# Decoder layer: gated delta attention, MLP, cross-attention and routed experts

A Trainium2 kernel in raw Bass, and a series of changes to it. Each change is traced through the code, then its result is given.

The kernel runs a decoder layer as a chain of phases: `build_prepare`, `build_delta`, `build_mlp`, `build_cross`, `build_route` and `build_experts`, all working in one SBUF arena and one PSUM tensor of eight banks. Inside a phase each engine has its own instruction stream, and counted semaphores order every producer and consumer. `build_delta` pipelines 16 heads through `all_heads`: each `body` finishes head `h` (back) and starts head `f = h + 1` (front). `build_experts` does the same for 16 groups of four experts through `groups`, with weights held in a ring of four slots and activations in double buffers. `build_cross` loads one context matrix per batch into two buffers, `cb[0]` and `cb[1]`, each with its own load semaphore.

## The inputs

The reference program's inputs, by name, type and shape:

~~~text
x: float32 [8, 128, 256]
ctx_2048: float32 [8, 128, 256]
L0_attn_wq: float32 [256, 2048]
L0_attn_wk: float32 [256, 2048]
L0_attn_wv: float32 [256, 2048]
L0_attn_conv_q: float32 [4, 2048]
L0_attn_conv_k: float32 [4, 2048]
L0_attn_conv_v: float32 [4, 2048]
L0_attn_wfa: float32 [256, 128]
L0_attn_wfb: float32 [128, 16]
L0_attn_wb: float32 [256, 16]
L0_attn_wga: float32 [256, 128]
L0_attn_wgb: float32 [128, 2048]
L0_attn_a_log: float32 [16]
L0_attn_dt_bias: float32 [16]
L0_attn_o_norm_w: float32 [128]
L0_attn_wo: float32 [2048, 256]
L0_attn_ln1_w: float32 [256]
L0_attn_ln2_w: float32 [256]
L0_attn_w_gate: float32 [256, 1024]
L0_attn_w_up: float32 [256, 1024]
L0_attn_w_down: float32 [1024, 256]
L0_xattn_gamma: float32 []
L0_ffn_w_router: float32 [64, 256]
L0_ffn_w_gate: float32 [64, 256, 192]
L0_ffn_w_up: float32 [64, 256, 192]
L0_ffn_w_down: float32 [64, 192, 256]
L0_ffn_w_sh_gate: float32 [256, 192]
L0_ffn_w_sh_up: float32 [256, 192]
L0_ffn_w_sh_down: float32 [192, 256]
~~~

## The kernel

This version passes the check below. Parts that the changes do not touch are left out, as marked.

~~~python
from contextlib import ExitStack
import concourse.bass as bass
from concourse import mybir
ACT = mybir.ActivationFunctionType
ALU = mybir.AluOpType
F32 = mybir.dt.float32
BF16 = mybir.dt.bfloat16
U32 = mybir.dt.uint32
AX_X = mybir.AxisListType.X
P = 128
B = 8
D = 256
KD = D // P
TOK = B * P
H = 16
HALF = TOK // 2
LV = 6
I1 = 1024
NI = I1 // P
XH = 8
XD = P // XH
E = 64
K4 = 4
C = 32
SLOTS = E * C
I2 = 192
IH = I2 // 2
GRP = P // C
NG = E // GRP
RING = 4
QB = 32
NQ = P // QB
CONST = {}
# ... lines 34 to 38 left out
NCONST = _at
HT_CONV, HT_G, HT_SB, HT = 0, 12, 12 + B, 12 + 2 * B
def constant_table(np):
# ... lines 42 to 60 left out
    put("iota", np.arange(E)[None, :])
    put("evenodd", np.concatenate([(r // XD) % 2 == 0, (r // XD) % 2 == 1], axis=1))
    return t
def need(eng, sem, count):
    if not isinstance(count, int) or count > 0:
        eng.wait_ge(sem, count)
def clear_semaphores(nc, sems):
    numbers = sorted(s.num for s in sems)
    runs, start = [], 0
    for i in range(1, len(numbers) + 1):
        if i == len(numbers) or numbers[i] != numbers[i - 1] + 1:
            runs.append(range(numbers[start], numbers[i - 1] + 1))
            start = i
    with nc.Block() as block:
        @block.sync
        def _(sp):
            for run in runs:
                sp.sem_clear(run)
class Room:
    def __init__(self, arena, start):
        self.arena, self.at = arena, start
    def take(self, *shape):
        n = 1
        for s in shape:
            n *= s
        v = self.arena[:, self.at:self.at + n]
        self.at += n
        assert self.at <= self.arena.shape[1], self.at
        if len(shape) == 2:
            v = v.rearrange("p (a b) -> p a b", b=shape[1])
        elif len(shape) == 3:
            v = v.rearrange("p (a b c) -> p a b c", b=shape[1], c=shape[2])
        elif len(shape) == 4:
            v = v.rearrange("p (a b c d) -> p a b c d", b=shape[1], c=shape[2], d=shape[3])
        return v
def halves(v):
    return v.rearrange("p b t -> p (b t)")
def build_prepare(nc, a, fixed, room, ps):
# ... lines 99 to 107 left out
    dtb = room.take(H)
    ea = room.take(H)
    lowf = room.take(TOK)
    stats = room.take(B, 6)
    mv = room.take(B, 2)
    sm = room.take(6, B)
    spt, sp1, spr = room.take(B, H), room.take(B, H), room.take(B, H)
    sgm = room.take(B, H)
    cexp = room.take(4)
    consts, x0, hT, lowg, heads = fixed["consts"], fixed["x0"], fixed["hT"], fixed["lowg"], fixed["heads"]
    def const(name):
        return consts[:, CONST[name][0]:CONST[name][1]]
    hps = ps[:, 0:2 * TOK].rearrange("p (k n) -> p k n", k=KD)
    tps = ps[:, 4 * HALF:4 * HALF + 3 * 64].rearrange("p (j r) -> p j r", j=3)
    fps = ps[:, 5 * HALF:7 * HALF]
    gps = ps[:, 0:TOK]
    zps = ps[:, 7 * HALF:7 * HALF + 2 * B * H].rearrange("p (s b h) -> p s b h", s=2, b=B)
    made = []
    with ExitStack() as ctx:
        def sem(name):
            made.append(ctx.enter_context(nc.semaphore(name)))
            return made[-1]
        x_in, w_in, c_in = sem("x_in"), sem("w_in"), sem("c_in")
        stat_made, rstd_made, h_made = sem("stat_made"), sem("rstd_made"), sem("h_made")
        hT_done, hT_made, taps_done = sem("hT_done"), sem("hT_made"), sem("taps_done")
        taps_made, lowf_done, lowf_made, small_done = sem("taps_made"), sem("lowf_done"), sem("lowf_made"), sem("small_done")
        lowg_done, decay_in, decay_sp, ea_made = sem("lowg_done"), sem("decay_in"), sem("decay_sp"), sem("ea_made")
        beta_made, pool_step, vec_step, act_step = sem("beta_made"), sem("pool_step"), sem("vec_step"), sem("act_step")
        block = ctx.enter_context(nc.Block())
        @block.sync
        def _(sp):
            sp.dma_start(x_sb, a["x"].rearrange("b t d -> t b d")).then_inc(x_in, 16)
            sp.dma_start(consts, a["consts"]).then_inc(c_in, 16)
            for dst, src in ((wfa, a["wfa"]), (wga, a["wga"]), (wb, a["wb"])):
                sp.dma_start(dst, src.rearrange("(k p) n -> p k n", p=P)).then_inc(w_in, 16)
            sp.dma_start(wfb, a["wfb"]).then_inc(w_in, 16)
            for j, name in enumerate(("conv_q", "conv_k", "conv_v")):
                sp.dma_start(taps[0:64, j, :], a[name].rearrange("i (h c) -> (i h) c", c=P)).then_inc(w_in, 16)
            sp.dma_start(alog, a["a_log"].partition_broadcast(P)).then_inc(w_in, 16)
            sp.dma_start(dtb, a["dt_bias"].partition_broadcast(P)).then_inc(w_in, 16)
            with nc.allow_non_contiguous_dma(reason="256 single weights, feature on partition"):
                for k in range(KD):
                    sp.dma_start(ln1[:, k:k + 1], a["ln1_w"].rearrange("(k p o) -> k p o", p=P, o=1)[k]).then_inc(w_in, 16)
            sp.dma_start(fixed["onw"], a["o_norm_w"].rearrange("(p o) -> p o", o=1)).then_inc(w_in, 16)
        W_ALL = 16 * 12
        @block.vector
        def _(dve):
            dve.wait_ge(x_in, 16)
            for b in range(B):
                nc.vector.bn_stats(stats[:, b, :], x_sb[:, b, :]).then_inc(vec_step, 1)
            for b in range(B):
                dve.wait_ge(vec_step, b + 1)
                nc.vector.bn_aggr(mv[:, b, :], stats[:, b, :]).then_inc(stat_made, 1)
            dve.wait_ge(rstd_made, 2)
# ... lines 162 to 167 left out
            for j in range(3):
                nc.vector.tensor_copy(heads[:, :, 4 * j:4 * j + 4].rearrange("p h i -> p i h"),
                                      tps[:, j, :].rearrange("p (i h) -> p i h", i=4)).then_inc(taps_made, 1)
            dve.wait_ge(small_done, 1)
            nc.vector.tensor_tensor(spt, zps[:, 0], dtb.unsqueeze(1).broadcast_to([P, B, H]), ALU.add).then_inc(decay_in, 1)
            dve.wait_ge(decay_sp, 1)
            dve.wait_ge(act_step, 3)
            nc.vector.tensor_tensor(spt, sp1, spr, ALU.add).then_inc(vec_step, 1)
            dve.wait_ge(ea_made, 1)
            dve.wait_ge(vec_step, B + 1)
            nc.vector.scalar_tensor_tensor(heads[:, :, HT_G:HT_G + B].rearrange("p h b -> p b h"), spt, -1.0,
                                           ea.unsqueeze(1).broadcast_to([P, B, H]), ALU.mult, ALU.mult)
        @block.gpsimd
        def _(pool):
            nc.gpsimd.memset(cexp[:, 0:1], -0.5).then_inc(pool_step, 1)
            nc.gpsimd.memset(cexp[:, 1:2], 0.5).then_inc(pool_step, 1)
            nc.gpsimd.memset(fixed["mhalf"], -0.5).then_inc(pool_step, 1)
            pool.wait_ge(stat_made, B)
            pool.wait_ge(pool_step, 3)
            var = mv[:, :, 1]
            mh = cexp[:, 0:1].broadcast_to([P, B])
            nc.gpsimd.tensor_scalar(sm[:, 1, :], var, 1e-5, None, ALU.add).then_inc(pool_step, 1)
            pool.wait_ge(pool_step, 4)
            nc.gpsimd.tensor_tensor(sm[:, 0, :], sm[:, 1, :], mh, ALU.pow).then_inc(rstd_made, 1)
            pool.wait_ge(rstd_made, 1)
            nc.gpsimd.tensor_tensor(sm[:, 2, :], var, sm[:, 0, :], ALU.mult).then_inc(pool_step, 1)
            pool.wait_ge(pool_step, 5)
            nc.gpsimd.tensor_tensor(sm[:, 3, :], sm[:, 2, :], sm[:, 0, :], ALU.mult).then_inc(pool_step, 1)
            pool.wait_ge(pool_step, 6)
            nc.gpsimd.tensor_scalar(sm[:, 1, :], sm[:, 3, :], 1e-6, None, ALU.add).then_inc(pool_step, 1)
            pool.wait_ge(pool_step, 7)
            nc.gpsimd.tensor_tensor(sm[:, 5, :], sm[:, 1, :], mh, ALU.pow).then_inc(pool_step, 1)
            pool.wait_ge(pool_step, 8)
            nc.gpsimd.tensor_tensor(sm[:, 4, :], sm[:, 5, :], sm[:, 0, :], ALU.mult).then_inc(rstd_made, 1)
            pool.wait_ge(beta_made, 1)
            nc.gpsimd.tensor_tensor(heads[:, :, HT_SB:HT_SB + B].rearrange("p h b -> p b h"), sgm,
                                    cexp[:, 1:2].unsqueeze(1).broadcast_to([P, B, H]), ALU.pow)
        @block.scalar
        def _(act):
            act.wait_ge(w_in, W_ALL)
            nc.scalar.activation(ea, alog, ACT.Exp).then_inc(ea_made, 1)
            act.wait_ge(hT_done, 1)
            for k in range(KD):
                nc.scalar.activation(hT[:, k, :], hps[:, k, :], ACT.Copy, scale=ln1[:, k:k + 1]).then_inc(hT_made, 1)
            act.wait_ge(lowf_done, 1)
            nc.scalar.activation(lowf, fps, ACT.Copy).then_inc(lowf_made, 1)
            act.wait_ge(lowg_done, 1)
            nc.scalar.activation(lowg, gps, ACT.Copy)
            act.wait_ge(decay_in, 1)
            nc.scalar.activation(sgm, zps[:, 1], ACT.Sigmoid).then_inc(beta_made, 1)
            nc.scalar.activation(sp1, spt, ACT.Abs).then_inc(act_step, 1)
            act.wait_ge(act_step, 1)
            nc.scalar.activation(sp1, sp1, ACT.Exp, scale=-1.0).then_inc(act_step, 1)
            nc.scalar.activation(spr, spt, ACT.Relu).then_inc(act_step, 1)
            act.wait_ge(act_step, 2)
            nc.scalar.activation(sp1, sp1, ACT.Ln, bias=1.0).then_inc(decay_sp, 1)
        @block.tensor
        def _(pe):
            pe.wait_ge(c_in, 16)
            pe.wait_ge(w_in, W_ALL)
            ident = const("ident")
            for j in range(3):
# ... lines 230 to 243 left out
            for b in range(B):
                for k in range(KD):
                    nc.tensor.matmul(zps[:, 1, b, :], hT[:, k, b * P:(b + 1) * P], wb[:, k, :],
                                     start=(k == 0), stop=(k == KD - 1))
                last = nc.tensor.matmul(zps[:, 0, b, :], lowf[:, b * P:(b + 1) * P], wfb, start=True, stop=True)
            last.then_inc(small_done, 1)
    return made
def build_delta(nc, a, fixed, room, ps):
    consts, hT, lowg, heads, o_all = fixed["consts"], fixed["hT"], fixed["lowg"], fixed["heads"], fixed["o_all"]
    onw, mhalf = fixed["onw"], fixed["mhalf"]
    def const(name):
        return consts[:, CONST[name][0]:CONST[name][1]]
    ident, incl, ones = const("ident"), const("incl"), const("ones")
# ... lines 257 to 293 left out
    def four(v):
        return v.rearrange("p b (q j) -> p b q j", q=NQ)
    def over_b(v, n):
        return v.unsqueeze(1).broadcast_to([P, B, n])
    def pattern(name):
        return const(name).rearrange("p (q j) -> p q j", q=NQ).unsqueeze(1).broadcast_to([P, B, NQ, QB])
    made = []
    with ExitStack() as ctx:
        def sem(name):
            made.append(ctx.enter_context(nc.semaphore(name)))
            return made[-1]
        w_in = sem("head_w_in")
        small_made = sem("small_made")
        proj_done = [sem(f"{n}_proj_done") for n in ("q", "k", "v", "gate")]
        tap0_made = [sem(f"{n}_tap0_made") for n in "qkv"]
        conv_made = [sem(f"{n}_conv_made") for n in "qkv"]
        silu_made = [sem(f"{n}_silu_made") for n in ("q", "k", "v", "gate")]
# ... lines 311 to 319 left out
        w_done, w_made, r_made, xr_done, u_made = sem("w_done"), sem("w_made"), sem("r_made"), sem("xr_done"), sem("u_made")
        o_done, og_made, osq_made, osum_done, osum_made = sem("o_done"), sem("og_made"), sem("osq_made"), sem("osum_done"), sem("osum_made")
        ro_made, rorep_done, head_made, pool_step = sem("ro_made"), sem("rorep_done"), sem("head_made"), sem("norm_step")
        block = ctx.enter_context(nc.Block())
        def all_heads(eng, body):
            body(-1, 1, False, True)
            with eng.Fori(0, (H - 2) // 2) as i:
                body(i * 2, 0, True, True)
                body(i * 2 + 1, 1, True, True)
            body(H - 2, 0, True, True)
            body(H - 1, 1, True, False)
        @block.sync
        def _(sp):
            def body(f):
                need(sp, proj_done[3], f)
                sp.nop(nofuse=True)
                for j, name in enumerate(("wq", "wk", "wv")):
                    sp.dma_start(wqkv[:, j], a[name].rearrange("(k p) (h c) -> h p k c", p=P, c=P)[f]).then_inc(w_in, 16)
                sp.dma_start(wg, a["wgb"].rearrange("p (h c) -> h p c", c=P)[f]).then_inc(w_in, 16)
            body(0)
            with sp.Fori(1, H) as f:
                body(f)
        @block.tensor
        def _(pe):
# ... lines 344 to 358 left out
            def body(h, par, back, front):
# ... lines 360 to 449 left out
                if back:
                    pe.wait_ge(u_made, h + 1)
                    each(pd, lambda b: u[:, b, :], lambda b: pt[par][:, b, :], o_done)
                    pe.wait_ge(osq_made, h + 1)
                    for b in range(B):
                        last = nc.tensor.matmul(osum_ps[:, b:b + 1], osq[:, b, :], ones[:, 0:1], start=True, stop=True)
# ... lines 456 to 461 left out
        def _(act):
            def tap0(j, f):
# ... lines 464 to 466 left out
                nc.scalar.activation(halves(conv[j]), halves((pa, pb, pa)[j]), ACT.Copy,
                                     scale=small[:, 4 * j + 3:4 * j + 4]).then_inc(tap0_made[j], 1)
            def silu(j, f):
                act.wait_ge(conv_made[j], 3 * f + 3)
# ... lines 471 to 475 left out
            def body(h, par, back, front):
# ... lines 477 to 499 left out
                if front:
                    act.wait_ge(diff_done, f + 1)
                    need(act, pt_made, f)
                    nc.scalar.activation(halves(dec), halves(pa), ACT.Exp).then_inc(exp_made, 1)
                if back:
                    act.wait_ge(cx_done, LV * h + LV)
                    nc.scalar.activation(halves(rr), halves(pd), ACT.Copy).then_inc(r_made, 1)
                    act.wait_ge(o_done, h + 1)
                    nc.scalar.activation(halves(osq), halves(pd), ACT.Square).then_inc(osq_made, 1)
            all_heads(act, body)
        @block.vector
        def _(dve):
            def tap(j, f, shift):
# ... lines 513 to 516 left out
                nc.vector.scalar_tensor_tensor(conv[j][:, :, shift:], (pa, pb, pa)[j][:, :, :P - shift],
                                               small[:, 4 * j + 3 - shift:4 * j + 4 - shift], conv[j][:, :, shift:],
                                               ALU.mult, ALU.add).then_inc(conv_made[j], 1)
            def body(h, par, back, front):
                f = h + 1
# ... lines 522 to 577 left out
                if back:
# ... lines 579 to 581 left out
                    dve.wait_ge(zdiag_made, h + 1)
                    nc.vector.tensor_tensor(halves(z6), halves(z6), halves(t5), ALU.add).then_inc(z6_made, 1)
                if front:
                    dve.wait_ge(sums_done, f + 1)
# ... lines 586 to 595 left out
                        dve.wait_ge(cmask_made, LV * (f - 1))
                        dve.wait_ge(ltc_made, f - 1)
                    nc.vector.tensor_tensor(halves(lt[fpar]), halves(pa), halves(dec), ALU.mult).then_inc(lt_made, 1)
                    dve.wait_ge(qk_done, f + 1)
                    nc.vector.tensor_tensor(halves(pt[fpar]), halves(pb), halves(dec), ALU.mult).then_inc(pt_made, 1)
                if back:
                    dve.wait_ge(osq_made, h + 1)
                    nc.vector.scalar_tensor_tensor(halves(og), halves(pd), onw, halves(gates[par]),
                                                   ALU.mult, ALU.mult).then_inc(og_made, 1)
                    dve.wait_ge(osum_done, h + 1)
                    nc.vector.tensor_copy(o_sum, osum_ps).then_inc(osum_made, 1)
                    dve.wait_ge(rorep_done, h + 1)
                    nc.vector.tensor_tensor(o_all[:, h, :], halves(og), halves(pd), ALU.mult).then_inc(head_made, 1)
            all_heads(dve, body)
        @block.gpsimd
        def _(pool):
            mh = mhalf.broadcast_to([P, 2 * B])
            steps = [0]
            def body(h, par, back, front):
# ... lines 615 to 643 left out
                if front:
# ... lines 645 to 647 left out
                    pool.nop(nofuse=True)
                    nc.gpsimd.tensor_scalar(pw[:, 0, :], qk_sum, 1e-6, None, ALU.add).then_inc(pool_step, 1)
                    pool.wait_ge(pool_step, n + 1)
                    nc.gpsimd.tensor_tensor(pw[:, 1, :], pw[:, 0, :], mh, ALU.pow).then_inc(pool_step, 1)
                    pool.wait_ge(pool_step, n + 2)
                    nc.gpsimd.tensor_tensor(rk, pw[:, 1, 0:B], small[:, HT_SB:HT_SB + B], ALU.mult).then_inc(rk_made, 1)
                    nc.gpsimd.tensor_scalar(rq[fpar][:, 0, :], pw[:, 1, B:2 * B], float(P) ** -0.5, None, ALU.mult).then_inc(pool_step, 1)
                    pool.wait_ge(pool_step, n + 3)
                    nc.gpsimd.tensor_tensor(rq[fpar][:, 1, :], rq[fpar][:, 0, :], rq[fpar][:, 0, :], ALU.mult).then_inc(pool_step, 1)
                    pool.wait_ge(exp_made, f + 1)
                    nc.gpsimd.tensor_tensor(dec, dec, over_b(incl, P), ALU.mult).then_inc(dec_made, 1)
                if back:
                    pool.wait_ge(osum_made, h + 1)
                    need(pool, rorep_done, h)
                    pool.wait_ge(pool_step, 4 * h + 4)
                    nc.gpsimd.tensor_tensor(pw[:, 2, 0:B], o_sum, rq[par][:, 1, :], ALU.mult).then_inc(norm_o, 1)
                    pool.wait_ge(norm_o, 3 * h + 1)
                    pool.nop(nofuse=True)
                    nc.gpsimd.tensor_scalar(pw[:, 3, 0:B], pw[:, 2, 0:B], 1.0 / P, 1e-6, ALU.mult, ALU.add).then_inc(norm_o, 1)
                    pool.wait_ge(norm_o, 3 * h + 2)
                    nc.gpsimd.tensor_tensor(pw[:, 4, 0:B], pw[:, 3, 0:B], mh[:, 0:B], ALU.pow).then_inc(norm_o, 1)
                    pool.wait_ge(norm_o, 3 * h + 3)
                    nc.gpsimd.tensor_tensor(ro, pw[:, 4, 0:B], rq[par][:, 0, :], ALU.mult).then_inc(ro_made, 1)
            norm_o = sem("onorm_step")
            all_heads(pool, body)
    return made
def build_mlp(nc, a, fixed, room, ps):
    consts, x0, o_all, x1 = fixed["consts"], fixed["x0"], fixed["o_all"], fixed["x1"]
    ident = consts[:, CONST["ident"][0]:CONST["ident"][1]]
    wo = room.take(H, D)
    w_gate = room.take(KD, I1)
    w_up = room.take(KD, I1)
# ... lines 680 to 690 left out
    with ExitStack() as ctx:
        def sem(name):
            return ctx.enter_context(nc.semaphore(name))
# ... lines 694 to 700 left out
        def _(sp):
            for part in range(4):
                sp.dma_start(wo[:, 4 * part:4 * part + 4, :],
                             a["wo"].rearrange("(h c) n -> c h n", c=P)[:, 4 * part:4 * part + 4, :]).then_inc(wo_in, 16)
            sp.dma_start(w_gate, a["w_gate"].rearrange("(k p) n -> p k n", p=P)).then_inc(w_in, 16)
            sp.dma_start(w_up, a["w_up"].rearrange("(k p) n -> p k n", p=P)).then_inc(w_in, 16)
            sp.dma_start(w_down, a["w_down"].rearrange("(c p) n -> p c n", p=P)).then_inc(w_in, 16)
            sp.dma_start(xr, a["x"].rearrange("b t d -> t b d")).then_inc(x_in, 16)
            with nc.allow_non_contiguous_dma(reason="256 single weights, feature on partition"):
                for k in range(KD):
                    sp.dma_start(ln2[:, k:k + 1], a["ln2_w"].rearrange("(k p o) -> k p o", p=P, o=1)[k]).then_inc(x_in, 16)
# ... lines 712 to 752 left out
        def _(dve):
            for b in range(B):
                if b % 2 == 0:
                    dve.wait_ge(oproj_done, b // 2 + 1)
                nc.vector.tensor_tensor(xa[:, b, :], x0[:, b, :], tok_cols(b), ALU.add).then_inc(xa_made, 1)
            dve.wait_ge(rms_made, 1)
            for b in range(B):
                nc.vector.tensor_scalar(h2[:, b, :], xa[:, b, :], rms[:, b:b + 1], None, ALU.mult).then_inc(h2_made, 1)
            for c in range(NI):
                dve.wait_ge(sg_made, c + 1)
                dve.wait_ge(up_done, c + 1)
                nc.vector.tensor_tensor(mT[:, c, :], sg[c % 2], up_ps(c), ALU.mult).then_inc(m_made, 1)
            dve.wait_ge(xr_made, 1)
            for b in range(0, B, 2):
                dve.wait_ge(down_done, b // 2 + 1)
                nc.vector.tensor_tensor(x1[:, b:b + 2, :].rearrange("p b d -> p (b d)"),
                                        xr[:, b:b + 2, :].rearrange("p b d -> p (b d)"), ps[:, b * D:(b + 2) * D], ALU.add)
        @block.scalar
        def _(act):
            for b in range(B):
                act.wait_ge(xa_made, b + 1)
                if b:
                    act.wait_ge(ms_made, b)
                nc.scalar.activation(sqr, xa[:, b, :], ACT.Square, accum_out=ms[:, b:b + 1]).then_inc(ms_made, 1)
            act.wait_ge(x_in, 48)
            act.wait_ge(h2T_done, 1)
            for k in range(KD):
                nc.scalar.activation(h2T[:, k, :], hps[:, k, :], ACT.Copy, scale=ln2[:, k:k + 1]).then_inc(h2T_made, 1)
            for c in range(NI):
                act.wait_ge(gate_done, c + 1)
                if c >= 2:
                    act.wait_ge(m_made, c - 1)
                nc.scalar.activation(sg[c % 2], gate_ps(c), ACT.Silu).then_inc(sg_made, 1)
        @block.gpsimd
        def _(pool):
            pool.wait_ge(ms_made, B)
            nc.gpsimd.tensor_scalar(tmp, ms, 1.0 / D, 1e-6, ALU.mult, ALU.add).then_inc(pool_step, 1)
            pool.wait_ge(pool_step, 1)
            nc.gpsimd.tensor_tensor(rms, tmp, fixed["mhalf"].broadcast_to([P, B]), ALU.pow).then_inc(rms_made, 1)
            pool.wait_ge(x_in, 48)
            nc.gpsimd.tensor_tensor(xr, xr, xa, ALU.add).then_inc(xr_made, 1)
def layernorm_stats(nc, dve, pool_like, x, stats, mv, done, step):
    for b in range(B):
# ... lines 796 to 807 left out
LOADS = 5 * 16
def build_cross(nc, a, fixed, room, ps, ring, ring_in):
# ... lines 810 to 812 left out
    NJ = XH // 2
# ... lines 814 to 826 left out
    def bank(i):
        return ps[:, i * HALF:(i + 1) * HALF]
    res_ps = bank(4)[:, 0:2 * XH * (XD + 1)].rearrange("p (q h c) -> p q h c", q=2, h=XH)
    cT_ps = bank(5)[:, 0:2 * P].rearrange("p (l h c) -> p l h c", l=2, h=XH)
    rT_ps = bank(6)[:, 0:D]
    NU = NJ * 2
    with ExitStack() as ctx:
        def sem(name):
            return ctx.enter_context(nc.semaphore(name))
        stat_step, stat_made, r_step, r_made, yq_made = sem("xstat_step"), sem("xstat_made"), sem("xr_step"), sem("xr_made"), sem("yq_made")
        gam_in, cb_in, yb_made, cm_made = sem("gam_in"), [sem(f"ctx_in{i}") for i in range(2)], sem("yb_made"), sem("cm_made")
        cT_done, cT_made, ones_made = sem("cT_done"), sem("cT_made"), sem("cT_ones_made")
        s_done, max_made, exp_made, pT_done, pT_made, res_done = sem("score_done"), sem("max_made"), sem("xexp_made"), sem("pT_done"), sem("pT_made"), sem("res_done")
        rec_made, ret_made, rT_done, x2_made = sem("rec_made"), sem("ret_made"), sem("rT_done"), sem("x2_made")
        block = ctx.enter_context(nc.Block())
        @block.sync
        def _(sp):
            sp.dma_start(gam, a["gamma"].partition_broadcast(P)).then_inc(gam_in, 16)
            def load(b, par):
                if not (isinstance(b, int) and b < 2):
                    sp.wait_ge(cm_made, 2 * b - 2)
                    sp.nop(nofuse=True)
                    sp.wait_ge(cT_done, b - 1)
                    sp.nop(nofuse=True)
                sp.dma_start(cb[par], a["ctx"][b]).then_inc(cb_in[par], 16)
            load(0, 0)
            load(1, 1)
            for g in range(RING):
                expert_loads(sp, a, ring, g, g, ring_in[g])
            with sp.Fori(1, B // 2) as i:
                load(i * 2, 0)
                load(i * 2 + 1, 1)
        @block.gpsimd
        def _(pool):
            for par in range(2):
                nc.gpsimd.memset(cT[par][:, :, :, XD:XD + 1], 1.0).then_inc(ones_made, 1)
            pool.wait_ge(stat_made, B)
            nc.gpsimd.tensor_scalar(r1, mv[:, :, 1], 1e-5, None, ALU.add).then_inc(r_step, 1)
            pool.wait_ge(r_step, 1)
            nc.gpsimd.tensor_tensor(r2, r1, mhalf.broadcast_to([P, B]), ALU.pow).then_inc(r_step, 1)
            pool.wait_ge(r_step, 2)
            nc.gpsimd.tensor_scalar(r3, r2, XD ** -0.5, None, ALU.mult).then_inc(r_made, 1)
            def body(b, par):
                need(pool, s_done, 0)
                if not (isinstance(b, int) and b < 2):
                    pool.wait_ge(s_done, NU * b - NU)
                pool.wait_ge(yq_made, B)
                pool.nop(nofuse=True)
                nc.gpsimd.tensor_copy(yb[par], yq[:, b, :]).then_inc(yb_made, 1)
                pool.wait_ge(cb_in[par], 16 * turn(b, 2))
                pool.nop(nofuse=True)
                for o in range(2):
                    nc.gpsimd.tensor_scalar(cm[par][:, o, :], cb[par], evenodd[:, o:o + 1], None, ALU.mult).then_inc(cm_made, 1)
            body(0, 0)
            body(1, 1)
            with pool.Fori(1, B // 2) as i:
                body(i * 2, 0)
                body(i * 2 + 1, 1)
        @block.tensor
        def _(pe):
            def scores(b, par, un):
                j, q = un // 2, un % 2
                need(pe, exp_made, NU * b + un - 1)
                s = slice(j * QB, (j + 1) * QB)
                nc.tensor.matmul(bank(un % 2), yb[par][s, q * P:(q + 1) * P], cm[par][s].rearrange("p o l -> p (o l)"),
                                 start=True, stop=True).then_inc(s_done, 1)
            def ctx_T(b, par):
                pe.wait_ge(cb_in[par], 16 * turn(b, 2))
                need(pe, cT_made, b)
                for l in range(2):
                    last = nc.tensor.transpose(bank(5)[:, l * P:(l + 1) * P], cb[par][:, l * P:(l + 1) * P], ident)
                last.then_inc(cT_done, 1)
            def transposes(b, un):
                pe.wait_ge(exp_made, NU * b + un + 1)
# ... lines 901 to 917 left out
            def body(b, par):
                ctx_T(b, par)
                pe.wait_ge(yb_made, b + 1)
                pe.wait_ge(cm_made, 2 * b + 2)
                scores(b, par, 0)
                scores(b, par, 1)
                for un in range(NU):
                    transposes(b, un)
                    if un + 2 < NU:
                        scores(b, par, un + 2)
                    if un:
                        values(b, par, un - 1)
                values(b, par, NU - 1)
                pe.wait_ge(ret_made, b + 1)
                need(pe, x2_made, b)
                for q in range(2):
                    last = nc.tensor.transpose(rT_ps[:, q * P:(q + 1) * P], ret[:, q].rearrange("p h c -> p (h c)"), ident)
                last.then_inc(rT_done, 1)
# ... lines 936 to 941 left out
        def _(dve):
# ... lines 943 to 945 left out
            for b in range(B):
                nc.vector.tensor_scalar(yq[:, b, :], x1[:, b, :], mv[:, b, 0:1], r3[:, b:b + 1],
                                        ALU.subtract, ALU.mult).then_inc(yq_made, 1)
            dve.wait_ge(gam_in, 16)
            def maxima(b, un):
                dve.wait_ge(s_done, NU * b + un + 1)
                need(dve, exp_made, NU * b + un - 1)
                nc.vector.tensor_reduce(nmax[:, un % 2, :], bank(un % 2).rearrange("p (o l) -> p o l", o=2), AX_X, ALU.max,
                                        negate=True).then_inc(max_made, 1)
            def copy_T(b, un):
                dve.wait_ge(pT_done, NU * b + un + 1)
                need(dve, res_done, NU * b + un - 1)
                nc.vector.tensor_copy(prT[un % 2].rearrange("p o l q -> p (o l q)"), bank(2 + un % 2)).then_inc(pT_made, 1)
            def body(b, par):
# ... lines 960 to 975 left out
                dve.wait_ge(rT_done, b + 1)
                nc.vector.scalar_tensor_tensor(x1[:, b, :], rT_ps, gam, x1[:, b, :], ALU.mult, ALU.add).then_inc(x2_made, 1)
            body(0, 0)
            body(1, 1)
# ... lines 980 to 983 left out
        def _(act):
            def body(b, par):
                for un in range(NU):
                    act.wait_ge(max_made, NU * b + un + 1)
                    need(act, pT_done, NU * b + un - 1)
                    for o in range(2):
                        last = nc.scalar.activation(pr[un % 2][:, o, :], bank(un % 2)[:, o * D:(o + 1) * D], ACT.Exp,
                                                    bias=nmax[:, un % 2, o:o + 1])
                    last.then_inc(exp_made, 1)
            body(0, 0)
            body(1, 1)
            with act.Fori(1, B // 2) as i:
                body(i * 2, 0)
                body(i * 2 + 1, 1)
def build_route(nc, a, fixed, room, ps, scratch):
    consts, x2, mhalf = fixed["consts"], fixed["x1"], fixed["mhalf"]
    def const(name):
        return consts[:, CONST[name][0]:CONST[name][1]]
# ... lines 1002 to 1023 left out
    with ExitStack() as ctx:
        def sem(name):
            return ctx.enter_context(nc.semaphore(name))
# ... lines 1027 to 1036 left out
        def _(sp):
            sp.dma_start(wr[0:E], a["w_router"]).then_inc(wr_in, 16)
# ... lines 1039 to 1064 left out
        def _(act):
            nc.scalar.activation(onesb, const("ones"), ACT.Copy).then_inc(cvt, 1)
            nc.scalar.activation(beforeb, const("before"), ACT.Copy).then_inc(cvt, 1)
            act.wait_ge(wrT_done, 1)
            nc.scalar.activation(wrT, wps, ACT.Copy).then_inc(wrT_made, 1)
            act.wait_ge(xfT_done, 1)
            for k in range(KD):
                nc.scalar.activation(xfT[:, k, :], hps[:, k, :], ACT.Copy).then_inc(xfT_made, 1)
            act.wait_ge(ex_in, 1)
            nc.scalar.activation(ex, ex, ACT.Exp).then_inc(ex_made, 1)
        @block.vector
        def _(dve):
# ... lines 1077 to 1101 left out
            then(nc.vector.tensor_tensor(m2[1], oh[2], oh[3], ALU.add))
            nc.vector.tensor_tensor(mb, m2[0], m2[1], ALU.add).then_inc(m_made, 1)
            dve.wait_ge(ex_made, 1)
            then(nc.vector.tensor_reduce(sm.rearrange("p b o -> p (b o)"), ex, AX_X, ALU.add))
# ... lines 1106 to 1113 left out
            then(nc.vector.scalar_tensor_tensor(sf, sl, float(-SLOTS), val, ALU.add, ALU.mult))
            nc.vector.tensor_scalar(slots, sf, float(SLOTS), None, ALU.add).then_inc(slots_made, 1)
        @block.gpsimd
        def _(pool):
            pool.wait_ge(stat_made, B)
            nc.gpsimd.tensor_scalar(r1, mv[:, :, 1], 1e-5, None, ALU.add).then_inc(r_step, 1)
            pool.wait_ge(r_step, 1)
            nc.gpsimd.tensor_tensor(r2, r1, mhalf.broadcast_to([P, B]), ALU.pow).then_inc(r_step, 1)
            pool.wait_ge(slots_made, 1)
            for b in range(B):
                for j in range(K4):
                    nc.gpsimd.indirect_dma_start(
                        scratch["rows"], bass.IndirectOffsetOnAxis(slots[:, j, b:b + 1], 0), xf[:, b, :], None,
                        bounds_check=SLOTS - 1, oob_is_err=False).then_inc(rows_out, 16)
            pool.wait_ge(rows_out, 16 * B * K4)
def build_experts(nc, a, fixed, room, ps, scratch, ring, ring_in, out):
# ... lines 1130 to 1144 left out
    def bank(i):
        return ps[:, i * HALF:(i + 1) * HALF]
    with ExitStack() as ctx:
        def sem(name):
            return ctx.enter_context(nc.semaphore(name))
# ... lines 1150 to 1155 left out
            sem("sh_gate_done"), sem("sh_up_done"), sem("sh_sg_made"), sem("sh_m_made"), sem("sh_done"), sem("base_made"))
        yg_in = [sem(f"yg_in{i}") for i in range(4)]
        acc_step, out_done = sem("acc_step"), sem("out_done")
        block = ctx.enter_context(nc.Block())
        def groups(eng, body):
            body(-1, RING - 1, False, True)
            with eng.Fori(0, (NG - RING) // RING) as i:
                for s in range(RING):
                    body(i * RING + s, s, True, True)
            for s in range(RING):
                body(NG - RING + s, s, True, s < RING - 1)
        @block.sync
        def _(sp):
            for dst, name in ((wsg, "sh_gate"), (wsu, "sh_up")):
                sp.dma_start(dst, a[name].rearrange("(k p) n -> p k n", p=P)).then_inc(ws_in, 16)
            sp.dma_start(wsd[0:IH], a["sh_down"].rearrange("(c p) n -> p c n", p=IH)).then_inc(ws_in, 16)
            def rows(g, par):
                if not (isinstance(g, int) and g < 2):
                    sp.wait_ge(xT_done, g - 1)
                    sp.nop(nofuse=True)
                sp.dma_start(xg[par], scratch["rows"].rearrange("(g p) d -> g p d", p=P)[g]).then_inc(xg_in[par], 16)
            rows(0, 0)
            rows(1, 1)
            with sp.Fori(0, (NG - RING) // RING) as i:
                for s in range(RING):
                    rows(i * RING + (s + 2), s % 2)
                    sp.wait_ge(y_done, i * RING + (s + 1))
                    sp.nop(nofuse=True)
                    expert_loads(sp, a, ring, i * RING + (s + RING), s, ring_in[s])
            rows(NG - 2, 0)
            rows(NG - 1, 1)
        @block.tensor
        def _(pe):
            def body(g, s, back, front):
                f, fs = g + 1, (s + 1) % RING
                par, fpar = s % 2, (s + 1) % 2
                if front:
                    pe.wait_ge(xg_in[fpar], 16 * turn(f, 2))
                    need(pe, xT_made, f - 1)
                    for k in range(KD):
# ... lines 1196 to 1204 left out
                if front:
                    pe.wait_ge(xT_made, f + 1)
                    pe.wait_ge(ring_in[fs], LOADS * turn(f, RING))
                    need(pe, gu_made, f - 1)
                    for e in range(GRP):
# ... lines 1210 to 1240 left out
        def _(act):
# ... lines 1242 to 1246 left out
            def body(g, s, back, front):
                f = g + 1
                par, fpar = s % 2, (s + 1) % 2
                if front:
                    act.wait_ge(gu_done, f + 1)
                    need(act, gu_made, f - 1)
                    nc.scalar.activation(sg[fpar], bank(2 + fpar)[:, 0:I2], ACT.Silu).then_inc(sg_made, 1)
                if back:
                    act.wait_ge(y_done, g + 1)
                    if not (isinstance(g, int) and g < 2):
                        act.wait_ge(y_out[par], 16 * turn(g, 2) - 16)
                    nc.scalar.activation(y[par], bank(6 + par)[:, 0:D], ACT.Copy).then_inc(y_made, 1)
                    act.wait_ge(y_made, g + 1)
                    act.dma_start(scratch["results"][0:SLOTS].rearrange("(g p) d -> g p d", p=P)[g], y[par]).then_inc(y_out[par], 16)
# ... lines 1261 to 1266 left out
        def _(dve):
# ... lines 1268 to 1272 left out
            nc.vector.tensor_tensor(acc[1].rearrange("p b d -> p (b d)"), x2.rearrange("p b d -> p (b d)"),
                                    ps[:, 2 * TOK:4 * TOK], ALU.add).then_inc(base_made, 1)
            def body(g, s, back, front):
                f = g + 1
                par, fpar = s % 2, (s + 1) % 2
                if front:
                    dve.wait_ge(xT_done, f + 1)
                    need(dve, gu_done, f - 1)
                    nc.vector.tensor_copy(xT[fpar].rearrange("p k c -> p (k c)"), bank(fpar)[:, 0:D]).then_inc(xT_made, 1)
                if back:
                    dve.wait_ge(guT_done, g + 1)
                    nc.vector.tensor_copy(guT[par][0:IH].rearrange("p c n -> p (c n)"), bank(4 + par)[0:IH, 0:2 * P]).then_inc(guT_made, 1)
                if front:
                    dve.wait_ge(sg_made, f + 1)
                    need(dve, guT_done, f - 1)
                    nc.vector.tensor_tensor(gu[fpar], sg[fpar], bank(2 + fpar)[:, I2:2 * I2], ALU.mult).then_inc(gu_made, 1)
            groups(dve, body)
            dve.wait_ge(base_made, 1)
            for b in range(B):
                dve.wait_ge(yg_in[b % 4], 16 * K4 * (b // 4 + 1))
                for j in range(K4):
                    if j:
                        dve.wait_ge(acc_step, K4 * b + j)
                    nc.vector.scalar_tensor_tensor(acc[j % 2][:, b, :],
                                                   yg[b % 4][:, j, :], wtok[:, b, j:j + 1], acc[(j + 1) % 2][:, b, :],
                                                   ALU.mult, ALU.add).then_inc(acc_step, 1)
        @block.gpsimd
        def _(pool):
            for par in range(2):
                pool.wait_ge(y_out[par], 16 * (NG // 2))
            for b in range(B):
                if b >= 4:
                    pool.wait_ge(acc_step, K4 * (b - 3))
                for j in range(K4):
                    nc.gpsimd.indirect_dma_start(yg[b % 4][:, j, :], None, scratch["results"],
                                                 bass.IndirectOffsetOnAxis(slots[:, j, b:b + 1], 0),
                                                 bounds_check=SLOTS, oob_is_err=True).then_inc(yg_in[b % 4], 16)
def turn(g, n):
    return g // n + 1
NAMES = {
# ... lines 1313 to 1320 left out
ARENA = 53200
def decoder_kernel(nc, a, out, scratch):
    with ExitStack() as ctx:
        arena = ctx.enter_context(nc.sbuf_tensor("arena", [P, ARENA], F32))
        psum = ctx.enter_context(nc.psum_tensor("psum", [P, 8 * HALF], F32))
        ring_in = [ctx.enter_context(nc.semaphore(f"ring_in{i}")) for i in range(RING)]
        zero_out = ctx.enter_context(nc.semaphore("zero_out"))
# ... lines 1328 to 1330 left out
        low = base.at
        fixed["hT"] = base.take(KD, TOK)
        fixed["lowg"] = base.take(TOK)
        fixed["heads"] = base.take(H, HT)
        after_prepare = base.at
        prep = Room(arena, after_prepare)
        clear_semaphores(nc, build_prepare(nc, a, fixed, prep, ps))
        fixed["o_all"] = base.take(H, TOK)
        clear_semaphores(nc, build_delta(nc, a, fixed, base, ps))
        fixed["x1"] = Room(arena, low).take(B, D)
        build_mlp(nc, a, fixed, Room(arena, after_prepare + H * TOK), ps)
        rest = Room(arena, low + B * D)
        ring = {"wgu": [rest.take(GRP, KD, 2 * I2) for _ in range(RING)], "wd": [rest.take(GRP, 2, D) for _ in range(RING)]}
        fixed["xfT"] = rest.take(KD, TOK)
        fixed["wtok"] = rest.take(B, K4)
# ... lines 1346 to 1350 left out
def build_zero(nc, room, scratch, zero_out):
    z = room.take(D)
    with ExitStack() as ctx:
        z_made = ctx.enter_context(nc.semaphore("zeros_made"))
        block = ctx.enter_context(nc.Block())
        @block.gpsimd
        def _(pool):
            nc.gpsimd.memset(z, 0.0).then_inc(z_made, 1)
        @block.sync
        def _(sp):
            sp.wait_ge(z_made, 1)
            sp.dma_start(scratch["rows"].rearrange("(g p) d -> p g d", p=P),
                         z.unsqueeze(1).broadcast_to([P, SLOTS // P, D])).then_inc(zero_out, 16)
            sp.dma_start(scratch["results"][SLOTS:SLOTS + 1], z[0:1]).then_inc(zero_out, 16)
            sp.wait_ge(zero_out, 32)
def kernel(**inputs):
# ... lines 1367 to 1377 left out
    for key, v in arrays.items():
        a[key[3:]] = nc.dram_tensor(key, v.shape, mybir.dt.from_np(v.dtype), kind="ExternalInput").ap()
    out = nc.dram_tensor("out", (B, P, D), F32, kind="ExternalOutput").ap()
    scratch = {"rows": nc.dram_tensor("rows", (SLOTS, D), F32, kind="Internal").ap(),
               "results": nc.dram_tensor("results", (SLOTS + 1, D), F32, kind="Internal").ap()}
# ... lines 1383 to 1386 left out
~~~

## The check

Each version is built for the chip and then run in the instruction-level simulator with its race detector on. The run must end, and the outputs must be finite and agree with the reference within bounds. A version can fail by a data race (a PSUM bank conflict among them), a semaphore race, a deadlock, NaN or inf, wrong values, a read of memory that it has not written, or a refusal by the build. The simulator fills memory that was never written with NaN and refuses most reads of bytes that still belong to an earlier tile.

## Change 1, to the kernel above

~~~diff
--- before.py
+++ after.py
@@ -323,7 +323,9 @@
         block = ctx.enter_context(nc.Block())
         def all_heads(eng, body):
             body(-1, 1, False, True)
-            with eng.Fori(0, (H - 2) // 2) as i:
+            body(0, 0, True, True)
+            body(1, 1, True, True)
+            with eng.Fori(1, (H - 2) // 2) as i:
                 body(i * 2, 0, True, True)
                 body(i * 2 + 1, 1, True, True)
             body(H - 2, 0, True, True)
@@ -867,7 +869,6 @@
             pool.wait_ge(r_step, 2)
             nc.gpsimd.tensor_scalar(r3, r2, XD ** -0.5, None, ALU.mult).then_inc(r_made, 1)
             def body(b, par):
-                need(pool, s_done, 0)
                 if not (isinstance(b, int) and b < 2):
                     pool.wait_ge(s_done, NU * b - NU)
                 pool.wait_ge(yq_made, B)
@@ -1159,7 +1160,9 @@
         block = ctx.enter_context(nc.Block())
         def groups(eng, body):
             body(-1, RING - 1, False, True)
-            with eng.Fori(0, (NG - RING) // RING) as i:
+            for s in range(RING):
+                body(s, s, True, True)
+            with eng.Fori(1, (NG - RING) // RING) as i:
                 for s in range(RING):
                     body(i * RING + s, s, True, True)
             for s in range(RING):
~~~

The change unrolls the first loop pass of `all_heads` and `groups` into direct calls with integer indices, starts both `Fori` loops at 1, and drops `need(pool, s_done, 0)` from the `build_cross` pool body. Two things are to be checked: whether every head and group still runs exactly once, in order, on every engine, and whether every wait that `need` or an `isinstance` guard omits for an integer index was already satisfied.

`H` is 16, so the old loop made heads 0 to 13. Now two direct calls make heads 0 and 1, `eng.Fori(1, (H - 2) // 2)` makes 2 to 13, and the last two calls make 14 and 15, with `par` still the head modulo 2. `NG` is 16 and `RING` is 4: direct calls make groups 0 to 3, the loop makes 4 to 11, and the tail makes 12 to 15. Each helper emits this one order for whichever engine it is given, so nothing is skipped or repeated.

`need` omits an integer count only when it is 0 or less. `need(pool, rorep_done, h)` at head 0 and `need(act, gu_made, f - 1)` at group 0 both ask 0, which a semaphore counted up from zero already meets; `need(act, pt_made, f)` at head 0 asks 1 and is emitted. The guard on `y_out[par]` skips groups 0 and 1, where `16 * turn(g, 2) - 16` is 0, and group 2 still waits for 16. `need(pool, s_done, 0)` emitted no instruction, so removing it takes none away.

Verdict: it passes the check.

Result: the version passed the check.

## Change 2, to the kernel above

~~~diff
--- before.py
+++ after.py
@@ -64,18 +64,6 @@
 def need(eng, sem, count):
     if not isinstance(count, int) or count > 0:
         eng.wait_ge(sem, count)
-def clear_semaphores(nc, sems):
-    numbers = sorted(s.num for s in sems)
-    runs, start = [], 0
-    for i in range(1, len(numbers) + 1):
-        if i == len(numbers) or numbers[i] != numbers[i - 1] + 1:
-            runs.append(range(numbers[start], numbers[i - 1] + 1))
-            start = i
-    with nc.Block() as block:
-        @block.sync
-        def _(sp):
-            for run in runs:
-                sp.sem_clear(run)
 class Room:
     def __init__(self, arena, start):
         self.arena, self.at = arena, start
@@ -122,11 +110,9 @@
     fps = ps[:, 5 * HALF:7 * HALF]
     gps = ps[:, 0:TOK]
     zps = ps[:, 7 * HALF:7 * HALF + 2 * B * H].rearrange("p (s b h) -> p s b h", s=2, b=B)
-    made = []
     with ExitStack() as ctx:
         def sem(name):
-            made.append(ctx.enter_context(nc.semaphore(name)))
-            return made[-1]
+            return ctx.enter_context(nc.semaphore(name))
         x_in, w_in, c_in = sem("x_in"), sem("w_in"), sem("c_in")
         stat_made, rstd_made, h_made = sem("stat_made"), sem("rstd_made"), sem("h_made")
         hT_done, hT_made, taps_done = sem("hT_done"), sem("hT_made"), sem("taps_done")
@@ -247,7 +233,6 @@
                                      start=(k == 0), stop=(k == KD - 1))
                 last = nc.tensor.matmul(zps[:, 0, b, :], lowf[:, b * P:(b + 1) * P], wfb, start=True, stop=True)
             last.then_inc(small_done, 1)
-    return made
 def build_delta(nc, a, fixed, room, ps):
     consts, hT, lowg, heads, o_all = fixed["consts"], fixed["hT"], fixed["lowg"], fixed["heads"], fixed["o_all"]
     onw, mhalf = fixed["onw"], fixed["mhalf"]
@@ -297,11 +282,9 @@
         return v.unsqueeze(1).broadcast_to([P, B, n])
     def pattern(name):
         return const(name).rearrange("p (q j) -> p q j", q=NQ).unsqueeze(1).broadcast_to([P, B, NQ, QB])
-    made = []
     with ExitStack() as ctx:
         def sem(name):
-            made.append(ctx.enter_context(nc.semaphore(name)))
-            return made[-1]
+            return ctx.enter_context(nc.semaphore(name))
         w_in = sem("head_w_in")
         small_made = sem("small_made")
         proj_done = [sem(f"{n}_proj_done") for n in ("q", "k", "v", "gate")]
@@ -670,7 +653,6 @@
                     nc.gpsimd.tensor_tensor(ro, pw[:, 4, 0:B], rq[par][:, 0, :], ALU.mult).then_inc(ro_made, 1)
             norm_o = sem("onorm_step")
             all_heads(pool, body)
-    return made
 def build_mlp(nc, a, fixed, room, ps):
     consts, x0, o_all, x1 = fixed["consts"], fixed["x0"], fixed["o_all"], fixed["x1"]
     ident = consts[:, CONST["ident"][0]:CONST["ident"][1]]
@@ -834,7 +816,7 @@
         def sem(name):
             return ctx.enter_context(nc.semaphore(name))
         stat_step, stat_made, r_step, r_made, yq_made = sem("xstat_step"), sem("xstat_made"), sem("xr_step"), sem("xr_made"), sem("yq_made")
-        gam_in, cb_in, yb_made, cm_made = sem("gam_in"), [sem(f"ctx_in{i}") for i in range(2)], sem("yb_made"), sem("cm_made")
+        gam_in, cb_in, yb_made, cm_made = sem("gam_in"), sem("ctx_in"), sem("yb_made"), sem("cm_made")
         cT_done, cT_made, ones_made = sem("cT_done"), sem("cT_made"), sem("cT_ones_made")
         s_done, max_made, exp_made, pT_done, pT_made, res_done = sem("score_done"), sem("max_made"), sem("xexp_made"), sem("pT_done"), sem("pT_made"), sem("res_done")
         rec_made, ret_made, rT_done, x2_made = sem("rec_made"), sem("ret_made"), sem("rT_done"), sem("x2_made")
@@ -848,7 +830,7 @@
                     sp.nop(nofuse=True)
                     sp.wait_ge(cT_done, b - 1)
                     sp.nop(nofuse=True)
-                sp.dma_start(cb[par], a["ctx"][b]).then_inc(cb_in[par], 16)
+                sp.dma_start(cb[par], a["ctx"][b]).then_inc(cb_in, 16)
             load(0, 0)
             load(1, 1)
             for g in range(RING):
@@ -873,7 +855,7 @@
                 pool.wait_ge(yq_made, B)
                 pool.nop(nofuse=True)
                 nc.gpsimd.tensor_copy(yb[par], yq[:, b, :]).then_inc(yb_made, 1)
-                pool.wait_ge(cb_in[par], 16 * turn(b, 2))
+                pool.wait_ge(cb_in, 16 * b + 16)
                 pool.nop(nofuse=True)
                 for o in range(2):
                     nc.gpsimd.tensor_scalar(cm[par][:, o, :], cb[par], evenodd[:, o:o + 1], None, ALU.mult).then_inc(cm_made, 1)
@@ -891,7 +873,7 @@
                 nc.tensor.matmul(bank(un % 2), yb[par][s, q * P:(q + 1) * P], cm[par][s].rearrange("p o l -> p (o l)"),
                                  start=True, stop=True).then_inc(s_done, 1)
             def ctx_T(b, par):
-                pe.wait_ge(cb_in[par], 16 * turn(b, 2))
+                pe.wait_ge(cb_in, 16 * b + 16)
                 need(pe, cT_made, b)
                 for l in range(2):
                     last = nc.tensor.transpose(bank(5)[:, l * P:(l + 1) * P], cb[par][:, l * P:(l + 1) * P], ident)
@@ -1334,9 +1316,9 @@
         fixed["heads"] = base.take(H, HT)
         after_prepare = base.at
         prep = Room(arena, after_prepare)
-        clear_semaphores(nc, build_prepare(nc, a, fixed, prep, ps))
+        build_prepare(nc, a, fixed, prep, ps)
         fixed["o_all"] = base.take(H, TOK)
-        clear_semaphores(nc, build_delta(nc, a, fixed, base, ps))
+        build_delta(nc, a, fixed, base, ps)
         fixed["x1"] = Room(arena, low).take(B, D)
         build_mlp(nc, a, fixed, Room(arena, after_prepare + H * TOK), ps)
         rest = Room(arena, low + B * D)
~~~

The change deletes `clear_semaphores` and its two calls, and replaces the two `cb_in` semaphores of `build_cross` with one, `ctx_in`, counted in steps of 16 per load. Two things are to be checked: whether every semaphore a later phase allocates starts at zero without the clears, and whether `cb_in` reaching `16 * b + 16` proves that load `b` has fully landed in `cb[par]`.

The deleted clears covered the semaphores of `build_prepare` and `build_delta`, while `build_cross` takes its own through `sem(name)`. Which numbers those calls receive is not printed, but nothing below rests on it: the second place is settled with `ctx_in` starting at zero.

`load(0, 0)` and `load(1, 1)` have integer `b` below 2, so the sync engine issues both with no wait between them, into `cb[0]` and `cb[1]`, and each adds 16 to the one `cb_in`. The Trainium skill's page "DMA: Bandwidth & Descriptors" says these 16 arrive piecemeal, one per DMA engine, and that two transfers in flight on one semaphore can fill a count together. Ten increments from load 0 and six from load 1 make 16 while part of `cb[0]` is still missing.

The tensor engine's `ctx_T(0, 0)` opens with `pe.wait_ge(cb_in, 16 * b + 16)`, that is 16, and then transposes `cb[0]`. The pool engine's wait has the same flaw but stands behind `yq_made` and the copy into `yb[par]`, so the tensor engine comes to its wait first. Either load can satisfy it: a semaphore race.

Verdict: it fails with a semaphore race.

Result: the version failed with a semaphore race.

~~~text
SemaphoreRace: PE (I-2757) waits for semaphore $206 ctx_in >= 16, which can be met by SP (I-2610) (incremented it to 16) and also by SP (I-2611) (incremented it to 32): on hardware the wait may pass after either.
~~~

## Change 3, to the kernel above

~~~diff
--- before.py
+++ after.py
@@ -64,18 +64,6 @@
 def need(eng, sem, count):
     if not isinstance(count, int) or count > 0:
         eng.wait_ge(sem, count)
-def clear_semaphores(nc, sems):
-    numbers = sorted(s.num for s in sems)
-    runs, start = [], 0
-    for i in range(1, len(numbers) + 1):
-        if i == len(numbers) or numbers[i] != numbers[i - 1] + 1:
-            runs.append(range(numbers[start], numbers[i - 1] + 1))
-            start = i
-    with nc.Block() as block:
-        @block.sync
-        def _(sp):
-            for run in runs:
-                sp.sem_clear(run)
 class Room:
     def __init__(self, arena, start):
         self.arena, self.at = arena, start
@@ -122,11 +110,9 @@
     fps = ps[:, 5 * HALF:7 * HALF]
     gps = ps[:, 0:TOK]
     zps = ps[:, 7 * HALF:7 * HALF + 2 * B * H].rearrange("p (s b h) -> p s b h", s=2, b=B)
-    made = []
     with ExitStack() as ctx:
         def sem(name):
-            made.append(ctx.enter_context(nc.semaphore(name)))
-            return made[-1]
+            return ctx.enter_context(nc.semaphore(name))
         x_in, w_in, c_in = sem("x_in"), sem("w_in"), sem("c_in")
         stat_made, rstd_made, h_made = sem("stat_made"), sem("rstd_made"), sem("h_made")
         hT_done, hT_made, taps_done = sem("hT_done"), sem("hT_made"), sem("taps_done")
@@ -247,7 +233,6 @@
                                      start=(k == 0), stop=(k == KD - 1))
                 last = nc.tensor.matmul(zps[:, 0, b, :], lowf[:, b * P:(b + 1) * P], wfb, start=True, stop=True)
             last.then_inc(small_done, 1)
-    return made
 def build_delta(nc, a, fixed, room, ps):
     consts, hT, lowg, heads, o_all = fixed["consts"], fixed["hT"], fixed["lowg"], fixed["heads"], fixed["o_all"]
     onw, mhalf = fixed["onw"], fixed["mhalf"]
@@ -297,11 +282,9 @@
         return v.unsqueeze(1).broadcast_to([P, B, n])
     def pattern(name):
         return const(name).rearrange("p (q j) -> p q j", q=NQ).unsqueeze(1).broadcast_to([P, B, NQ, QB])
-    made = []
     with ExitStack() as ctx:
         def sem(name):
-            made.append(ctx.enter_context(nc.semaphore(name)))
-            return made[-1]
+            return ctx.enter_context(nc.semaphore(name))
         w_in = sem("head_w_in")
         small_made = sem("small_made")
         proj_done = [sem(f"{n}_proj_done") for n in ("q", "k", "v", "gate")]
@@ -599,7 +582,7 @@
                     dve.wait_ge(qk_done, f + 1)
                     nc.vector.tensor_tensor(halves(pt[fpar]), halves(pb), halves(dec), ALU.mult).then_inc(pt_made, 1)
                 if back:
-                    dve.wait_ge(osq_made, h + 1)
+                    dve.wait_ge(o_done, h + 1)
                     nc.vector.scalar_tensor_tensor(halves(og), halves(pd), onw, halves(gates[par]),
                                                    ALU.mult, ALU.mult).then_inc(og_made, 1)
                     dve.wait_ge(osum_done, h + 1)
@@ -670,7 +653,6 @@
                     nc.gpsimd.tensor_tensor(ro, pw[:, 4, 0:B], rq[par][:, 0, :], ALU.mult).then_inc(ro_made, 1)
             norm_o = sem("onorm_step")
             all_heads(pool, body)
-    return made
 def build_mlp(nc, a, fixed, room, ps):
     consts, x0, o_all, x1 = fixed["consts"], fixed["x0"], fixed["o_all"], fixed["x1"]
     ident = consts[:, CONST["ident"][0]:CONST["ident"][1]]
@@ -834,7 +816,7 @@
         def sem(name):
             return ctx.enter_context(nc.semaphore(name))
         stat_step, stat_made, r_step, r_made, yq_made = sem("xstat_step"), sem("xstat_made"), sem("xr_step"), sem("xr_made"), sem("yq_made")
-        gam_in, cb_in, yb_made, cm_made = sem("gam_in"), [sem(f"ctx_in{i}") for i in range(2)], sem("yb_made"), sem("cm_made")
+        gam_in, cb_in, yb_made, cm_made = sem("gam_in"), sem("ctx_in"), sem("yb_made"), sem("cm_made")
         cT_done, cT_made, ones_made = sem("cT_done"), sem("cT_made"), sem("cT_ones_made")
         s_done, max_made, exp_made, pT_done, pT_made, res_done = sem("score_done"), sem("max_made"), sem("xexp_made"), sem("pT_done"), sem("pT_made"), sem("res_done")
         rec_made, ret_made, rT_done, x2_made = sem("rec_made"), sem("ret_made"), sem("rT_done"), sem("x2_made")
@@ -848,7 +830,7 @@
                     sp.nop(nofuse=True)
                     sp.wait_ge(cT_done, b - 1)
                     sp.nop(nofuse=True)
-                sp.dma_start(cb[par], a["ctx"][b]).then_inc(cb_in[par], 16)
+                sp.dma_start(cb[par], a["ctx"][b]).then_inc(cb_in, 16)
             load(0, 0)
             load(1, 1)
             for g in range(RING):
@@ -873,7 +855,7 @@
                 pool.wait_ge(yq_made, B)
                 pool.nop(nofuse=True)
                 nc.gpsimd.tensor_copy(yb[par], yq[:, b, :]).then_inc(yb_made, 1)
-                pool.wait_ge(cb_in[par], 16 * turn(b, 2))
+                pool.wait_ge(cb_in, 16 * b + 16)
                 pool.nop(nofuse=True)
                 for o in range(2):
                     nc.gpsimd.tensor_scalar(cm[par][:, o, :], cb[par], evenodd[:, o:o + 1], None, ALU.mult).then_inc(cm_made, 1)
@@ -891,7 +873,7 @@
                 nc.tensor.matmul(bank(un % 2), yb[par][s, q * P:(q + 1) * P], cm[par][s].rearrange("p o l -> p (o l)"),
                                  start=True, stop=True).then_inc(s_done, 1)
             def ctx_T(b, par):
-                pe.wait_ge(cb_in[par], 16 * turn(b, 2))
+                pe.wait_ge(cb_in, 16 * b + 16)
                 need(pe, cT_made, b)
                 for l in range(2):
                     last = nc.tensor.transpose(bank(5)[:, l * P:(l + 1) * P], cb[par][:, l * P:(l + 1) * P], ident)
@@ -1334,9 +1316,9 @@
         fixed["heads"] = base.take(H, HT)
         after_prepare = base.at
         prep = Room(arena, after_prepare)
-        clear_semaphores(nc, build_prepare(nc, a, fixed, prep, ps))
+        build_prepare(nc, a, fixed, prep, ps)
         fixed["o_all"] = base.take(H, TOK)
-        clear_semaphores(nc, build_delta(nc, a, fixed, base, ps))
+        build_delta(nc, a, fixed, base, ps)
         fixed["x1"] = Room(arena, low).take(B, D)
         build_mlp(nc, a, fixed, Room(arena, after_prepare + H * TOK), ps)
         rest = Room(arena, low + B * D)
~~~

The change deletes `clear_semaphores` and its calls, merges the two `cb_in` semaphores into one, and makes the vector engine's `og` step wait on `o_done` instead of `osq_made`. Two things are to be checked: whether the vector read of `pd` for `og` may proceed without waiting for the scalar `Square` read of `pd`, and whether `cb_in` reaching `16 * b + 16` proves load `b` has landed.

In `build_delta` the tensor engine's `each(pd, ..., o_done)` fills `pd` in PSUM. The scalar engine waits for `o_done` at `h + 1` and reads `halves(pd)` for `Square`, incrementing `osq_made`. The vector engine now also waits for `o_done` at `h + 1` and reads `halves(pd)` for `og`. Its next wait, on `osum_done`, whose matmuls follow `osq_made`, stands after that read, so it orders nothing here.

One increment therefore releases both engines onto the same banks and partitions. That both only read does not help: the Trainium skill's page "PSUM — Partial Sum Buffer" says a scalar read against a vector read of one bank and quadrant is a collision that the hardware does not arbitrate, and colliding readers mostly get wrong data. So the fault is real on a chip as well.

`load(0, 0)` and `load(1, 1)` both add 16 to the merged `cb_in` with no wait between them, so 16 can be a mixture of both and does not prove load 0 landed. This second fault lies in `build_cross`, which reads `x1`, a buffer taken only after `build_delta`; the unordered `pd` reads are met first.

Verdict: it fails with a data race.

Result: the version failed with a data race.

~~~text
PsumBankConflict: PSUM bank conflict (core 0): Activation READ(psum) and the earlier DVE READ(psum) both use PSUM bank 6, partitions 0-31, and nothing orders them: the earlier instruction is DVE instruction #86 and engine Activation is only synchronized with DVE instructions through #83. Two engines may not access one 2048-byte PSUM bank within the same 32-partition quadrant at the same time, reads included and whether or not their bytes overlap (here partitions 0-127 on DVE and 0-127 on Activation): the bank is one single-ported RAM per partition and the hardware does not arbitrate. On trn2 the NEFF runs to completion and NRT reports TRAINIUM_NC_ERROR_TYPE_PSUM_COLLISION (NRT_EXEC_COMPLETED_WITH_ERR, code 1004), a colliding read can return corrupted data and a colliding Activation or DVE write is mostly dropped; measured for every pairing of a PE write, an Activation read or write and a DVE read or write in one block, clean across quadrants and across banks. Order the two with a semaphore wait, or put them on different banks. (neuron-cc's scheduler fences such pairs, in a pass concourse does not run; Tile serializes the accesses to each PSUM bank.)
[cut]
~~~

## Change 4, to the kernel above

~~~diff
--- before.py
+++ after.py
@@ -64,18 +64,6 @@
 def need(eng, sem, count):
     if not isinstance(count, int) or count > 0:
         eng.wait_ge(sem, count)
-def clear_semaphores(nc, sems):
-    numbers = sorted(s.num for s in sems)
-    runs, start = [], 0
-    for i in range(1, len(numbers) + 1):
-        if i == len(numbers) or numbers[i] != numbers[i - 1] + 1:
-            runs.append(range(numbers[start], numbers[i - 1] + 1))
-            start = i
-    with nc.Block() as block:
-        @block.sync
-        def _(sp):
-            for run in runs:
-                sp.sem_clear(run)
 class Room:
     def __init__(self, arena, start):
         self.arena, self.at = arena, start
@@ -111,7 +99,7 @@
     stats = room.take(B, 6)
     mv = room.take(B, 2)
     sm = room.take(6, B)
-    spt, sp1, spr = room.take(B, H), room.take(B, H), room.take(B, H)
+    spt = room.take(B, H)
     sgm = room.take(B, H)
     cexp = room.take(4)
     consts, x0, hT, lowg, heads = fixed["consts"], fixed["x0"], fixed["hT"], fixed["lowg"], fixed["heads"]
@@ -122,17 +110,15 @@
     fps = ps[:, 5 * HALF:7 * HALF]
     gps = ps[:, 0:TOK]
     zps = ps[:, 7 * HALF:7 * HALF + 2 * B * H].rearrange("p (s b h) -> p s b h", s=2, b=B)
-    made = []
     with ExitStack() as ctx:
         def sem(name):
-            made.append(ctx.enter_context(nc.semaphore(name)))
-            return made[-1]
+            return ctx.enter_context(nc.semaphore(name))
         x_in, w_in, c_in = sem("x_in"), sem("w_in"), sem("c_in")
         stat_made, rstd_made, h_made = sem("stat_made"), sem("rstd_made"), sem("h_made")
         hT_done, hT_made, taps_done = sem("hT_done"), sem("hT_made"), sem("taps_done")
         taps_made, lowf_done, lowf_made, small_done = sem("taps_made"), sem("lowf_done"), sem("lowf_made"), sem("small_done")
         lowg_done, decay_in, decay_sp, ea_made = sem("lowg_done"), sem("decay_in"), sem("decay_sp"), sem("ea_made")
-        beta_made, pool_step, vec_step, act_step = sem("beta_made"), sem("pool_step"), sem("vec_step"), sem("act_step")
+        beta_made, pool_step, vec_step = sem("beta_made"), sem("pool_step"), sem("vec_step")
         block = ctx.enter_context(nc.Block())
         @block.sync
         def _(sp):
@@ -171,10 +157,7 @@
             dve.wait_ge(small_done, 1)
             nc.vector.tensor_tensor(spt, zps[:, 0], dtb.unsqueeze(1).broadcast_to([P, B, H]), ALU.add).then_inc(decay_in, 1)
             dve.wait_ge(decay_sp, 1)
-            dve.wait_ge(act_step, 3)
-            nc.vector.tensor_tensor(spt, sp1, spr, ALU.add).then_inc(vec_step, 1)
             dve.wait_ge(ea_made, 1)
-            dve.wait_ge(vec_step, B + 1)
             nc.vector.scalar_tensor_tensor(heads[:, :, HT_G:HT_G + B].rearrange("p h b -> p b h"), spt, -1.0,
                                            ea.unsqueeze(1).broadcast_to([P, B, H]), ALU.mult, ALU.mult)
         @block.gpsimd
@@ -215,12 +198,7 @@
             nc.scalar.activation(lowg, gps, ACT.Copy)
             act.wait_ge(decay_in, 1)
             nc.scalar.activation(sgm, zps[:, 1], ACT.Sigmoid).then_inc(beta_made, 1)
-            nc.scalar.activation(sp1, spt, ACT.Abs).then_inc(act_step, 1)
-            act.wait_ge(act_step, 1)
-            nc.scalar.activation(sp1, sp1, ACT.Exp, scale=-1.0).then_inc(act_step, 1)
-            nc.scalar.activation(spr, spt, ACT.Relu).then_inc(act_step, 1)
-            act.wait_ge(act_step, 2)
-            nc.scalar.activation(sp1, sp1, ACT.Ln, bias=1.0).then_inc(decay_sp, 1)
+            nc.scalar.activation(spt, spt, ACT.Softplus).then_inc(decay_sp, 1)
         @block.tensor
         def _(pe):
             pe.wait_ge(c_in, 16)
@@ -247,7 +225,6 @@
                                      start=(k == 0), stop=(k == KD - 1))
                 last = nc.tensor.matmul(zps[:, 0, b, :], lowf[:, b * P:(b + 1) * P], wfb, start=True, stop=True)
             last.then_inc(small_done, 1)
-    return made
 def build_delta(nc, a, fixed, room, ps):
     consts, hT, lowg, heads, o_all = fixed["consts"], fixed["hT"], fixed["lowg"], fixed["heads"], fixed["o_all"]
     onw, mhalf = fixed["onw"], fixed["mhalf"]
@@ -834,7 +811,7 @@
         def sem(name):
             return ctx.enter_context(nc.semaphore(name))
         stat_step, stat_made, r_step, r_made, yq_made = sem("xstat_step"), sem("xstat_made"), sem("xr_step"), sem("xr_made"), sem("yq_made")
-        gam_in, cb_in, yb_made, cm_made = sem("gam_in"), [sem(f"ctx_in{i}") for i in range(2)], sem("yb_made"), sem("cm_made")
+        gam_in, cb_in, yb_made, cm_made = sem("gam_in"), sem("ctx_in"), sem("yb_made"), sem("cm_made")
         cT_done, cT_made, ones_made = sem("cT_done"), sem("cT_made"), sem("cT_ones_made")
         s_done, max_made, exp_made, pT_done, pT_made, res_done = sem("score_done"), sem("max_made"), sem("xexp_made"), sem("pT_done"), sem("pT_made"), sem("res_done")
         rec_made, ret_made, rT_done, x2_made = sem("rec_made"), sem("ret_made"), sem("rT_done"), sem("x2_made")
@@ -848,7 +825,7 @@
                     sp.nop(nofuse=True)
                     sp.wait_ge(cT_done, b - 1)
                     sp.nop(nofuse=True)
-                sp.dma_start(cb[par], a["ctx"][b]).then_inc(cb_in[par], 16)
+                sp.dma_start(cb[par], a["ctx"][b]).then_inc(cb_in, 16)
             load(0, 0)
             load(1, 1)
             for g in range(RING):
@@ -873,7 +850,7 @@
                 pool.wait_ge(yq_made, B)
                 pool.nop(nofuse=True)
                 nc.gpsimd.tensor_copy(yb[par], yq[:, b, :]).then_inc(yb_made, 1)
-                pool.wait_ge(cb_in[par], 16 * turn(b, 2))
+                pool.wait_ge(cb_in, 16 * b + 16)
                 pool.nop(nofuse=True)
                 for o in range(2):
                     nc.gpsimd.tensor_scalar(cm[par][:, o, :], cb[par], evenodd[:, o:o + 1], None, ALU.mult).then_inc(cm_made, 1)
@@ -891,7 +868,7 @@
                 nc.tensor.matmul(bank(un % 2), yb[par][s, q * P:(q + 1) * P], cm[par][s].rearrange("p o l -> p (o l)"),
                                  start=True, stop=True).then_inc(s_done, 1)
             def ctx_T(b, par):
-                pe.wait_ge(cb_in[par], 16 * turn(b, 2))
+                pe.wait_ge(cb_in, 16 * b + 16)
                 need(pe, cT_made, b)
                 for l in range(2):
                     last = nc.tensor.transpose(bank(5)[:, l * P:(l + 1) * P], cb[par][:, l * P:(l + 1) * P], ident)
@@ -1334,9 +1311,9 @@
         fixed["heads"] = base.take(H, HT)
         after_prepare = base.at
         prep = Room(arena, after_prepare)
-        clear_semaphores(nc, build_prepare(nc, a, fixed, prep, ps))
+        build_prepare(nc, a, fixed, prep, ps)
         fixed["o_all"] = base.take(H, TOK)
-        clear_semaphores(nc, build_delta(nc, a, fixed, base, ps))
+        build_delta(nc, a, fixed, base, ps)
         fixed["x1"] = Room(arena, low).take(B, D)
         build_mlp(nc, a, fixed, Room(arena, after_prepare + H * TOK), ps)
         rest = Room(arena, low + B * D)
~~~

The change replaces the softplus sequence on both engines with one in-place `ACT.Softplus` on `spt`, drops `sp1`, `spr` and `act_step`, deletes `clear_semaphores`, and merges the two `cb_in` semaphores. Two things are to be checked: whether `cb_in` reaching `16 * b + 16` proves load `b` has landed in `cb[par]`, and whether `ACT.Softplus` is accepted and leaves the right `spt` before `decay_sp` releases its reader.

In `build_cross`, `load(0, 0)` and `load(1, 1)` take integer `b` below 2, so neither waits. The sync engine issues both at once, and each adds 16 to the same `cb_in`. The Trainium skill's page "DMA: Bandwidth & Descriptors" says the increments come singly from up to 16 DMA engines, and that one semaphore shared by two transfers in flight can reach a count before the first has landed. `ctx_T(0, 0)` makes the tensor engine wait for 16, then transpose `cb[0]`. Twelve increments from load 0 and four from load 1 meet that wait with `cb[0]` incomplete. The pool engine waits for the same mixed count, but only after `yq_made` and its copy, so the tensor engine gets there first.

In `build_prepare` the chain is complete: the vector engine writes `spt` and raises `decay_in`, the scalar engine applies `Softplus` in place and raises `decay_sp`, and the vector engine waits for that before reading `spt`. Softplus is the removed sum, relu(x) + ln(1 + e^-|x|). The `act_step` waits went together with all three of their increments, and the `vec_step` wait for `B + 1` went together with the last increment it counted. The semaphore race on `cb_in` decides.

Verdict: it fails with a semaphore race.

Result: the version failed with a semaphore race.

~~~text
SemaphoreRace: PE (I-2749) waits for semaphore $205 ctx_in >= 16, which can be met by SP (I-2602) (incremented it to 16) and also by SP (I-2603) (incremented it to 32): on hardware the wait may pass after either.
~~~
